# A change to a kernel

A Trainium2 kernel in raw Bass. Each change is traced through the code before it is run; then its result is given, and at the end why.

## The kernel

This version passes the check below. Parts that the changes do not touch are left out, as marked.

~~~python
from contextlib import ExitStack
import numpy as np
import concourse.bass as bass
from concourse import mybir
F32 = mybir.dt.float32
BF16 = mybir.dt.bfloat16
ALU = mybir.AluOpType
ACT = mybir.ActivationFunctionType
AX = mybir.AxisListType
P = 128
TOK = 100
CTX = 1444
HEADS = 16
DH = 8
PAIRS = HEADS // 2
GB = 4
GT = GB * TOK
KC = 121
CHUNKS = -(-CTX // KC)
KLAST = CTX - (CHUNKS - 1) * KC
BLK = 4 * KC
ISQ = float(DH) ** -0.5
SLOT = 64
MROWS = 2
TERMS = 6
K_PART = (0, 0, 0, 1, 1, 2)
Q_PART = (0, 1, 2, 0, 1, 0)
QBLK = CTX // 4
OPEN = 1
COLT = 4
NHALF = PAIRS // COLT
# ... lines 32 to 34 left out
        self.at, self.width = {}, 0
    def add(self, name, n):
        self.at[name] = (self.width, self.width + n)
# ... lines 38 to 43 left out
CONST = Layout()
# ... lines 45 to 61 left out
def build(nc, x, ctx_t, ctx_n, cond_t, weights, cols, rows, const, out, NB, last=99, probe=None):
    NG = NB // GB
    with ExitStack() as top:
        def keep(name, shape, dt=F32):
            return top.enter_context(nc.sbuf_tensor(name, shape, dt))
        X = keep("x_tokens", [TOK, NB, P])
        QT = keep("q_channels", [P, NB * TOK])
        AT = keep("attn_channels", [P, NHALF, NB * TOK])
        MOD = keep("modulation", [P, 16, NB])
        COND = keep("cond", [P, NB])
        C = keep("bias_columns", [P, COLS.width])
        K = keep("constants", [P, CONST.width])
        passed = top.enter_context(nc.semaphore("passed"))
        ctx_in = top.enter_context(nc.semaphore("ctx_in"))
        ident = K[:, CONST["ident"][0]:CONST["ident"][1]]
# ... lines 77 to 79 left out
        class Stage:
# ... lines 81 to 87 left out
            def sb(self, name, shape, dt=F32):
                return self.stack.enter_context(nc.sbuf_tensor(f"{self.name}_{name}", shape, dt))
            def sem(self, name):
                s = self.stack.enter_context(nc.semaphore(f"{self.name}_{name}"))
                self.sems.append(s)
                return s
# ... lines 94 to 105 left out
        class Chain:
            def __init__(self, eng, sem, it, per, own=False):
                self.eng, self.sem, self.it, self.per, self.n, self.own = eng, sem, it, per, 0, own
            def __call__(self, ins):
                self.n += 1
                ins.then_inc(self.sem, 1)
                if self.own:
                    self.eng.wait_ge(self.sem, OPEN + self.it * self.per + self.n)
                    self.eng.sem_inc(passed, 1)
                else:
                    self.eng.wait_ge(self.sem, OPEN + self.it * self.per + self.n)
# ... lines 117 to 119 left out
        with Stage("mods") as st:
            W = st.sb("w", [P, 16 * P])
            SC = st.sb("silu_cond", [P, NB])
# ... lines 123 to 159 left out
        class Norm:
# ... lines 161 to 194 left out
            def tensor(self, pe, g, bank):
                for k in range(GB):
                    pe.wait_ge(self.xn_ready, OPEN + g * GB + k + 1)
                    tr = pe.transpose(bank[:, k * TOK:(k + 1) * TOK], self.xn[:, k, :], ident[0:TOK, 0:TOK])
                tr.then_inc(self.xnT_ready, 1)
            def scalar(self, act, g, bank, scale, shift):
# ... lines 201 to 205 left out
                for k in range(GB):
                    act.activation(self.h[:, k * TOK:(k + 1) * TOK], bank[:, k * TOK:(k + 1) * TOK], ACT.Identity,
                                   scale=scale(g, k), bias=shift(g, k)).then_inc(self.h_ready, 1)
# ... lines 209 to 212 left out
        def pre(name, weights_name, scale, shift, eps, bk, bq):
            with Stage(name) as st:
                nw = 3 if bq else 2
                W = st.sb("w", [P, nw * P])
# ... lines 217 to 222 left out
                with st.block() as block:
# ... lines 224 to 241 left out
                    def _(pe):
                        pe.wait_ge(w_in, OPEN + 16)
                        with pe.Fori(0, NG) as g:
# ... lines 245 to 251 left out
                            for k in range(GB):
                                mm = pe.matmul(ps[0:TOK, 3, k * P:(k + 1) * P], norm.h[:, k * TOK:(k + 1) * TOK],
# ... lines 254 to 267 left out
        class Residual:
# ... lines 269 to 275 left out
            def product(self, pe, g, bank, W):
                for u in range(NHALF):
                    mm = pe.matmul(bank[:, 0:GT], W[:, u * P:(u + 1) * P], AT[:, u, bass.ds(g * GT, GT)],
# ... lines 279 to 289 left out
            def tensor(self, pe, g, bank):
                for k in range(GB):
                    pe.wait_ge(self.y_ready, OPEN + g * GB + k + 1)
                    tr = pe.transpose(bank[0:TOK, k * P:(k + 1) * P], self.y[:, k * TOK:(k + 1) * TOK], ident)
# ... lines 294 to 300 left out
        def mid(name, weights_name, bo, gate, scale, shift, bq):
            with Stage(name) as st:
                W = st.sb("w", [P, 3 * P])
# ... lines 304 to 340 left out
        def post(name, weights_name, bo, scale, shift, b1, b2, gate):
            with Stage(name) as st:
                W = st.sb("w", [P, 10 * P])
# ... lines 344 to 350 left out
                with st.block() as block:
# ... lines 352 to 363 left out
                    def _(pool):
                        norm.gpsimd_init(pool)
                        with pool.Fori(0, NG) as g:
                            norm.gpsimd(pool, g)
                    @block.tensor
                    def _(pe):
                        pe.wait_ge(w_in, OPEN + 16)
                        with pe.Fori(0, NG) as g:
# ... lines 372 to 376 left out
                            for n in range(4):
                                pe.matmul(ps[:, 4 + n, 0:GT], W[:, (2 + n) * P:(3 + n) * P], norm.h[:, :],
                                          start=True, stop=True).then_inc(hid_ps, 1)
                            for n in range(4):
                                pe.wait_ge(hid_ready, OPEN + g * 4 + n + 1)
                                mm = pe.matmul(ps[:, 3, 0:GT], W[:, (6 + n) * P:(7 + n) * P], hid[:, n, :],
                                               start=(n == 0), stop=(n == 3))
                            mm.then_inc(res2.y_ps, 1)
# ... lines 385 to 387 left out
                    def _(act):
                        with act.Fori(0, NG) as g:
                            norm.scalar(act, g, ps[:, 2, :], scale, shift)
                            for n in range(4):
                                act.wait_ge(hid_ps, OPEN + g * 4 + n + 1)
                                act.activation(hid[:, n, :], ps[:, 4 + n, 0:GT], ACT.Gelu_apprx_tanh,
                                               bias=col(b1, n)).then_inc(hid_ready, 1)
        def split_rest(pool, link, parts, rest):
            link(pool.tensor_copy(parts[1], rest))
            link(pool.tensor_tensor(parts[2], rest, parts[1], ALU.subtract))
        def split(pool, link, value, parts, rest):
            link(pool.tensor_copy(parts[0], value))
            link(pool.tensor_tensor(rest, value, parts[0], ALU.subtract))
            split_rest(pool, link, parts, rest)
        def slot_rows(a, j):
            at = a * SLOT + MROWS + j * DH
            return slice(at, at + DH)
        def at(count):
            return OPEN + (max(count, 0) if isinstance(count, int) else count)
        DEN_ROWS = [2 * DH + r % (2 * DH) for r in range(32)]
        NFIN = 6
        def finish(dve, link, o_read, bank, sel, den, b, bv):
            half = bank[:, 0:NHALF * 2 * TOK].rearrange("p (u a q) -> p u a q", u=NHALF, a=2)
            link(dve.tensor_scalar(sel[:, :, :], half[:, :, 0, :], mask[:, 0:1], None, ALU.mult))
            link(dve.scalar_tensor_tensor(sel[:, :, :], half[:, :, 1, :], mask[:, 1:2], sel[:, :, :], ALU.mult, ALU.add))
            dve.sem_inc(o_read, 1)
            link(dve.stream_shuffle(den[:, :, :], sel[:, :, :], DEN_ROWS))
            link(dve.reciprocal(den[:, :, :], den[:, :, :]))
            link(dve.tensor_tensor(sel[:, :, :], sel[:, :, :], den[:, :, :], ALU.mult))
            c0 = COLS[bv][0]
# ... lines 418 to 548 stand in the diff
            link(dve.tensor_copy(mcols[:, :, 0, :], hv))
            link(dve.tensor_tensor(mcols[:, :, 1, :], nmax[:, :].rearrange("q (p a) -> q a p", a=2), hv, ALU.subtract))
        def cross_attend(name, kv, bk, bv, loads_before, normed=False, eps=1e-6, modulated=False):
            spans = [(c * KC, KC if c < CHUNKS - 1 else KLAST) for c in range(CHUNKS)]
            NU = NHALF * CHUNKS
            blocks = [(t * BLK, min(BLK, CTX - t * BLK)) for t in range(3)]
            MAXK = CTX // 3 + 1
            MAXN = 3 * HEADS
            NQPART, NKPART = 4, 6
            NSHIFT = 4
            NV = 4
            NCTX = 32 if normed else 16
            NPACK = 2 * 2 * TERMS * 16
# ... lines 562 to 570 stand in the diff
                return range(upto[u + 1], upto[u + 2])
            with Stage(name) as st:
                ps = st.ps
                kx = [st.sb(f"k_packed{s}", [P, PAIRS, CTX], BF16) for s in range(3)]
                qx = [st.sb(f"q_packed{s}", [P, PAIRS, 2 * TOK], BF16) for s in range(3)]
                kp = [st.sb(f"k_part{i}", [P, CTX], BF16) for i in range(3)]
                qp = [st.sb(f"q_part{i}", [P, TOK], BF16) for i in range(3)]
                v = [st.sb(f"v_and_ones{s}", [KC, CHUNKS, PAIRS, 32]) for s in range(2)]
                krest = st.sb("k_rest", [P, CTX])
                qrest = st.sb("q_rest", [P, TOK])
                prob = st.sb("prob", [KC, 3, 2 * GT])
                zeros = st.sb("zeros", [P, PAIRS, TOK], BF16)
                bmax = st.sb("block_max", [TOK, MAXN])
                nmax = st.sb("minus_max", [TOK, HEADS])
                nmax1 = st.sb("minus_max_part", [TOK, HEADS], BF16)
                mcols = st.sb("shift_columns", [TOK, 2, MROWS, PAIRS])
                mrows = st.sb("shift_rows", [2 * MROWS * PAIRS, TOK], BF16)
                sel = st.sb("own_head", [P, NHALF, TOK])
                den = st.sb("denominators", [P, NHALF, TOK])
                W = st.sb("w", [P, 2 * P])
                xt_one = [st.sb(f"ctx_channels{s}", [P, CTX]) for s in range(1 if normed else 2)]
                xt = xt_one if not normed else xt_one * 2
                prepared, w_in = st.sem("prepared"), st.sem("w_in")
                k_ps, v_ps = st.sem("k_ps"), st.sem("v_ps")
                k1_ready, rest_ready = st.sem("k1_ready"), st.sem("rest_ready")
                qparts_ready, kparts_ready, cleared = st.sem("qparts_ready"), st.sem("kparts_ready"), st.sem("cleared")
                packed_in, shift_in = st.sem("packed_in"), st.sem("shift_in")
                v_ready = st.sem("v_ready")
                max_ps, max_done = st.sem("max_ps"), st.sem("max_done")
                shift_ps, shift_ready, shift_chain = st.sem("shift_ps"), st.sem("shift_ready"), st.sem("shift_chain")
                score_ps, prob_ready, pv_done = st.sem("score_ps"), st.sem("prob_ready"), st.sem("pv_done")
                fin, sums_read = st.sem("fin"), st.sem("sums_read")
                if normed:
# ... lines 604 to 614 left out
                def periods(eng, body):
                    body(-2, -2, False, False, True)
                    body(-1, -1, False, True, True)
                    with eng.Fori(0, (NB - 2) // 6) as i:
                        for r in range(6):
                            body(6 * i + r, r, True, True, True)
                    body(NB - 2, 0, True, True, False)
                    body(NB - 1, 1, True, False, False)
                with st.block() as block:
                    @block.sync
                    def _(sp):
                        weights_in(sp, W, kv, w_in)
                        sp.wait_ge(prepared, OPEN + 9)
                        def period(b, r, now, nxt, prep):
                            n, p = b + 1, b + 2
                            if prep:
                                sp.wait_ge(score_ps, at(b * NU))
                                sp.wait_ge(qparts_ready, at((p + 1) * NQPART))
                                sp.sem_inc(passed, 1)
                                for a in range(2):
                                    for j in range(TERMS):
                                        sp.dma_start(qx[(r + 2) % 3][slot_rows(a, j), :, a * TOK:(a + 1) * TOK],
                                                     qp[Q_PART[j]][a * SLOT:(a + 1) * SLOT, :]).then_inc(packed_in, 16)
# ... lines 638 to 691 left out
                    def _(pe):
                        pe.wait_ge(w_in, OPEN + 16)
                        def period(b, r, now, nxt, prep):
                            n, p = b + 1, b + 2
                            s, o, now_x, next_x = r % 2, 1 - r % 2, r % 3, (r + 1) % 3
                            def scores(u):
                                c, half_ = u // 2, u % 2
                                pe.wait_ge(prob_ready, at(b * NU + max(u - 1, 0)))
                                k0, kn = spans[c]
                                for i in range(4):
                                    pr = 4 * half_ + i
                                    mm = pe.matmul(ps[0:kn, 2 * (u % 2) + i // 2, (i % 2) * 2 * TOK:(i % 2 + 1) * 2 * TOK],
                                                   kx[now_x][:, pr, k0:k0 + kn], qx[now_x][:, pr, :], start=True, stop=True)
                                mm.then_inc(score_ps, 1)
                            def values(u):
                                c, half_ = u // 2, u % 2
                                if u == 0:
                                    pe.wait_ge(sums_read, at(b))
                                pe.wait_ge(prob_ready, at(b * NU + u + 1))
                                kn = spans[c][1]
                                for j in range(COLT):
                                    mm = pe.matmul(ps[32 * j:32 * j + 32, 7, half_ * 2 * TOK:(half_ + 1) * 2 * TOK],
                                                   v[s][0:kn, c, COLT * half_ + j, :], prob[0:kn, u % 3, j * 2 * TOK:(j + 1) * 2 * TOK],
                                                   start=(u == 0), stop=(u == NU - 1), tile_position=(0, 32 * j))
                                mm.then_inc(pv_done, 1)
                            def project_v(t):
                                pe.wait_ge(shift_ready, at(n))
                                pe.wait_ge(k1_ready, at((n + 1) * 3))
                                pe.wait_ge(rest_ready, at((n + 1) * 3))
                                pe.wait_ge(v_ready, at(n * NV + t))
                                if not normed:
# ... lines 723 to 725 left out
                                for c in range(4 * t, 4 * t + 4):
                                    k0, kn = spans[c]
                                    mm = pe.matmul(ps[0:kn, WORK, (c % 4) * P:(c % 4 + 1) * P], xt[o][:, k0:k0 + kn],
                                                   W[:, P:2 * P], start=True, stop=True)
                                mm.then_inc(v_ps, 1)
                            def turn(t):
                                pe.wait_ge(v_ready, at((n + 1) * NV))
                                pe.wait_ge(xt_ready, at(p * 3 + t))
                                pe.wait_ge(xn_ready, at(p * CHUNKS + 4 * t + 4))
                                for c in range(4 * t, 4 * t + 4):
                                    kn = spans[c][1]
                                    tr = pe.transpose(ps[:, WORK, (c % 4) * KC:(c % 4) * KC + kn],
                                                      xn[0:kn, c, :], ident[0:kn, 0:kn])
                                tr.then_inc(xnT_ps, 1)
                            def project_k(t):
                                if normed:
                                    pe.wait_ge(xt_ready, at((p + 1) * 3))
                                else:
                                    pe.wait_ge(ctx_in, loads_before + (p + 1) * NCTX)
                                    pe.wait_ge(v_ready, at((n + 1) * NV))
# ... lines 746 to 750 left out
                            def maximum(m):
                                h, t = m // 3, m % 3
                                if m == 0:
                                    pe.wait_ge(packed_in, at((n + 1) * NPACK))
                                    pe.wait_ge(cleared, at((n + 1) * 2))
                                pe.wait_ge(max_done, at(n * MAXN + max(m - 1, 0)))
                                pr, a, k0 = h // 2, h % 2, t * (CTX // 3)
                                pe.matmul(ps[0:TOK, MAXB + m % 2, 0:MAXK], qx[next_x][:, pr, a * TOK:(a + 1) * TOK],
                                          kx[next_x][:, pr, k0:k0 + MAXK], start=True, stop=True).then_inc(max_ps, 1)
                            def turn_shift():
                                pe.wait_ge(shift_chain, at((n + 1) * NSHIFT))
                                pe.wait_ge(v_ready, at((n + 1) * NV))
                                if prep:
                                    pe.wait_ge(k1_ready, at((p + 1) * 3))
                                    pe.wait_ge(rest_ready, at((p + 1) * 3))
                                pe.transpose(ps[0:2 * MROWS * PAIRS, WORK, 0:TOK],
                                             mcols[:, :, :, :].rearrange("q a i p -> q (a i p)"), ident[0:TOK, 0:TOK]).then_inc(shift_ps, 1)
                            for u in range(-1, NU):
                                ms = maxima_of(u) if nxt else ()
                                if now and u == 0:
                                    pe.wait_ge(shift_in, at(n * 32))
                                if now and u >= 0:
# ... lines 773 to 780 stand in the diff
                                    project_v(u - V_AT)
                                if prep and normed and T_AT <= u < T_AT + 3:
                                    turn(u - T_AT)
                                if prep and u in K_AT:
# ... lines 785 to 792 stand in the diff
                        act.wait_ge(prepared, OPEN + 9)
                        def period(b, r, now, nxt, prep):
                            n, p = b + 1, b + 2
                            s, o, now_x, next_x = r % 2, 1 - r % 2, r % 3, (r + 1) % 3
                            for u in range(-1, NU):
                                if now and u >= 0:
                                    kn = spans[u // 2][1]
                                    act.wait_ge(score_ps, at(b * NU + u + 1))
                                    act.wait_ge(pv_done, at(b * NU + max(u - 2, 0)))
                                    act.activation(prob[0:kn, u % 3, :].rearrange("p (i c) -> p i c", i=2),
                                                   ps[0:kn, 2 * (u % 2):2 * (u % 2) + 2, 0:GT], ACT.Exp, scale=ISQ).then_inc(prob_ready, 1)
                                if nxt and V_AT <= u < V_AT + 3:
                                    t = u - V_AT
                                    act.wait_ge(pv_done, at(b * NU))
                                    for c0, m, kn in [((0, 4, KC),), ((4, 4, KC),), ((8, 3, KC), (11, 1, KLAST))][t]:
                                        act.wait_ge(v_ps, at(n * 3 + t + 1))
                                        act.activation(v[o][0:kn, c0:c0 + m, :, 0:2 * DH],
                                                       ps[0:kn, WORK, (c0 % 4) * P:(c0 % 4 + m) * P].rearrange(
                                                           "p (c i d) -> p c i d", c=m, i=PAIRS), ACT.Copy).then_inc(v_ready, 1)
                                if prep and u == CLEAR_AT:
                                    act.wait_ge(score_ps, at(b * NU))
# ... lines 814 to 825 stand in the diff
                                if prep and normed and T_AT <= u < T_AT + 3:
                                    t = u - T_AT
                                    k0, kn = blocks[t]
                                    act.wait_ge(v_ps, at((n + 1) * 3))
                                    act.wait_ge(xnT_ps, at(p * 3 + t + 1))
                                    act.sem_inc(passed, 1)
                                    if modulated:
                                        act.activation(xt[s][:, k0:k0 + kn], ps[:, WORK, 0:kn], ACT.Identity,
                                                       scale=MOD[:, 14, bass.ds(p, 1)], bias=MOD[:, 15, bass.ds(p, 1)]).then_inc(xt_ready, 1)
                                    else:
                                        act.activation(xt[s][:, k0:k0 + kn], ps[:, WORK, 0:kn], ACT.Copy).then_inc(xt_ready, 1)
                                if prep and u in K_AT:
                                    t = K_AT.index(u)
                                    k0, kn = blocks[t]
                                    act.wait_ge(packed_in, at(p * NPACK))
                                    act.wait_ge(k_ps, at(p * 3 + t + 1))
                                    act.activation(kp[0][:, k0:k0 + kn], ps[:, WORK, 0:kn], ACT.Identity,
# ... lines 843 to 845 left out
                    def _(dve):
                        if normed:
                            dve.memset(mv[:, :, :], 0.0).then_inc(mv_zero, 1)
                            dve.wait_ge(mv_zero, OPEN + 1)
                        for s in range(2):
                            dve.memset(kx[s][:, :, :], 1.0).then_inc(prepared, 1)
                        def period(b, r, now, nxt, prep):
                            n, p = b + 1, b + 2
                            for u in range(-1, NU):
                                for m in maxima_of(u) if nxt else ():
                                    dve.wait_ge(max_ps, at(n * MAXN + m + 1))
                                    dve.tensor_reduce(bmax[:, m:m + 1], ps[0:TOK, MAXB + m % 2, 0:MAXK], AX.X, ALU.max).then_inc(max_done, 1)
                                if prep and normed and STATS_AT <= u < STATS_AT + 3:
                                    t = u - STATS_AT
                                    dve.wait_ge(ctx_in, loads_before + (p + 1) * NCTX)
                                    for c in range(4 * t, 4 * t + 4):
                                        kn = spans[c][1]
                                        dve.bn_stats(stats[0:kn, c, :], xn[0:kn, c, :]).then_inc(stats_done, 1)
                                    for c in range(4 * t, 4 * t + 4):
                                        kn = spans[c][1]
                                        dve.wait_ge(stats_done, at(p * 2 * CHUNKS + 8 * t + 4))
                                        dve.sem_inc(passed, 1)
                                        dve.bn_aggr(mv[0:kn, c, :], stats[0:kn, c, :]).then_inc(stats_done, 1)
# ... lines 869 to 875 stand in the diff
                                if prep and u - 1 in K_AT:
                                    t = K_AT.index(u - 1)
                                    k0, kn = blocks[t]
                                    dve.wait_ge(k1_ready, at(p * 3 + t + 1))
                                    dve.wait_ge(kparts_ready, at(p * NKPART))
                                    dve.scalar_tensor_tensor(krest[:, k0:k0 + kn], ps[:, WORK, 0:kn], col(bk), kp[0][:, k0:k0 + kn],
                                                             ALU.add, ALU.subtract).then_inc(rest_ready, 1)
                            if nxt:
                                link = Chain(dve, shift_chain, n, NSHIFT)
                                dve.wait_ge(max_done, at((n + 1) * MAXN))
                                link(dve.tensor_reduce(nmax[:, :], bmax[:, :].rearrange("q (h t) -> q h t", t=3), AX.X, ALU.max, negate=True))
                                shift_columns(dve, link, nmax, nmax1, mcols)
                                assert link.n == NSHIFT
                                dve.wait_ge(shift_ps, at(n + 1))
                                dve.wait_ge(shift_in, at(n * 32))
                                dve.tensor_copy(mrows[:, :], ps[0:2 * MROWS * PAIRS, WORK, 0:TOK]).then_inc(shift_ready, 1)
                            if now:
                                dve.wait_ge(pv_done, at(n * NU))
                                flink = Chain(dve, fin, b, NFIN)
                                finish(dve, flink, sums_read, ps[:, 7, :], sel, den, b, bv)
                                assert flink.n == NFIN
                        periods(dve, period)
        def pre2():
            with Stage("pre2") as st:
                W = st.sb("w", [P, 2 * P])
                w_in = st.sem("w_in")
                norm = Norm(st, "ln", 1e-5)
                q = st.sb("q", [P, GT])
                q_ps, q_ready, qk_ps, qk_out = st.sem("q_ps"), st.sem("q_ready"), st.sem("qk_ps"), st.sem("qk_out")
                ps = st.ps
                with st.block() as block:
# ... lines 907 to 910 left out
                    def _(dve):
                        with dve.Fori(0, NG) as g:
                            norm.vector(dve, g)
                            dve.wait_ge(norm.h_ready, OPEN + (g + 1) * GB)
                            dve.tensor_copy(KT[:, bass.ds(g * GT, GT)], norm.h[:, :]).then_inc(qk_out, 1)
                            dve.wait_ge(qk_ps, OPEN + g + 1)
                            dve.tensor_copy(QT[:, bass.ds(g * GT, GT)], ps[:, 2, 0:GT]).then_inc(qk_out, 1)
                    @block.gpsimd
                    def _(pool):
                        norm.gpsimd_init(pool)
                        with pool.Fori(0, NG) as g:
                            norm.gpsimd(pool, g)
                    @block.tensor
                    def _(pe):
                        pe.wait_ge(w_in, OPEN + 16)
                        with pe.Fori(0, NG) as g:
                            norm.tensor(pe, g, ps[:, 0, :])
                            pe.wait_ge(norm.h_ready, OPEN + (g + 1) * GB)
                            pe.matmul(ps[:, 1, 0:GT], W[:, 0:P], norm.h[:, :], start=True, stop=True).then_inc(q_ps, 1)
                            pe.wait_ge(q_ready, OPEN + g + 1)
                            pe.matmul(ps[:, 2, 0:GT], W[:, P:2 * P], q[:, :], start=True, stop=True).then_inc(qk_ps, 1)
                    @block.scalar
                    def _(act):
                        with act.Fori(0, NG) as g:
# ... lines 935 to 937 left out
                            act.sem_inc(passed, 1)
                            act.activation(q[:, :], ps[:, 1, 0:GT], ACT.Copy).then_inc(q_ready, 1)
        def attend2():
            scale = float(P) ** -0.5
            with Stage("attend2") as st:
# ... lines 943 to 946 left out
                prob = st.sb("prob", [TOK, CTX])
                probn = st.sb("prob_normal", [TOK, CTX])
                probT = st.sb("prob_turned", [KC, CHUNKS, TOK])
                mx = st.sb("minus_max", [TOK, 3])
                nm = st.sb("shift", [TOK, 1])
                den = st.sb("den", [TOK, 3])
# ... lines 953 to 955 left out
                q_ready, score_ps, chain = st.sem("q_ready"), st.sem("score_ps"), st.sem("chain")
                prob_ready, norm_ready, norm_chain = st.sem("prob_ready"), st.sem("norm_ready"), st.sem("norm_chain")
# ... lines 958 to 960 left out
                with st.block() as block:
# ... lines 962 to 973 left out
                    def _(pe):
                        with pe.Fori(0, NB) as b:
# ... lines 976 to 981 left out
                            for t in range(3):
                                pe.wait_ge(norm_ready, OPEN + b * 3 + t + 1)
                                for c in range(4 * t, 4 * t + 4):
                                    tr = pe.transpose(ps[0:rows_of[c], 3 + t, (c % 4) * TOK:(c % 4 + 1) * TOK],
# ... lines 986 to 989 left out
                            for c in range(CHUNKS):
                                if c % 4 == 0:
                                    pe.wait_ge(turned_ready, OPEN + (b * 4 + (c // 4 + 1 if c < 8 else 4)))
                                mm = pe.matmul(ps[:, 6, 0:TOK], xn[0:rows_of[c], c, :], probT[0:rows_of[c], c, :],
# ... lines 994 to 1031 left out
        def experts():
# ... lines 1033 to 1036 left out
            with Stage("experts") as st:
                ps = st.ps
                W = st.sb("w", [P, a])
# ... lines 1040 to 1064 left out
                with st.block() as block:
# ... lines 1066 to 1112 left out
                    def _(pe):
                        pe.wait_ge(w_in, OPEN + 32)
                        def over_inputs(o, w0, width, dst_cols=None):
                            for i in range(3):
                                mm = pe.matmul(o, W[:, w0 + i * width:w0 + i * width + P], comb[:, i, :], start=(i == 0), stop=(i == 2))
# ... lines 1118 to 1166 left out
        def pre3():
            with Stage("pre3") as st:
                W = st.sb("w", [P, P])
# ... lines 1170 to 1203 left out
        def post3():
            with Stage("post3") as st:
                W = st.sb("w", [P, 2 * P])
# ... lines 1207 to 1246 left out
        KT = V0 = None
# ... lines 1248 to 1272 left out
    groups = {
        "mod": cat(L0["ada_w"], L1["W_mod"], L3["Wss_q"], L3["Wss_kv"]),
        "pre0": cat(L0["qkv_w"][:, P:2 * P][:, PERM], L0["qkv_w"][:, 2 * P:], L0["qkv_w"][:, :P][:, PERM]),
        "mid0": cat(*halves(L0["self_o_w"]), L0["q_w"][:, PERM]),
        "kv0": cat(L0["kv_w"][:, :P][:, PERM], L0["kv_w"][:, P:]),
        "post0": cat(*halves(L0["cross_o_w"]), L0["mlp_w1"], *blocks(L0["mlp_w2"])),
# ... lines 1279 to 1310 left out
    own = (lane[:, None] // DH % 2 == np.arange(2)[None, :])
# ... lines 1312 to 1334 left out
~~~

## The check

Each version is built for the chip and then run in the instruction-level simulator with its race detector on. The run must end, and the outputs must be finite and agree with the reference within bounds. A version can fail by a data race, a semaphore race, a deadlock, NaN or inf, wrong values, a read of memory that it has not written, or a refusal by the build. The simulator fills memory that was never written with NaN and refuses most reads of bytes that still belong to an earlier tile.

## Change 1, to the kernel above

~~~diff
--- before.py
+++ after.py
@@ -418,131 +418,163 @@
             link(dve.tensor_tensor(AT[:, :, bass.ds(b * TOK, TOK)], sel[:, :, :],
                                    C[:, c0:c0 + NHALF].rearrange("p (u o) -> p u o", o=1).to_broadcast([P, NHALF, TOK]), ALU.add))
         def self_attend(name, bv):
-            NU = NHALF
-            MAXN = 4
+            NU = GB * NHALF
+            MAXN = GB * 4
             NPART = 8
+            NPACK = (2 + 2 * 2 * TERMS) * 16
+            SUMS = 4
             with Stage(name) as st:
                 ps = st.ps
-                kx = st.sb("k_packed", [P, PAIRS, TOK], BF16)
-                qx = st.sb("q_packed", [P, PAIRS, 2 * TOK], BF16)
-                kp = [st.sb(f"k_part{i}", [P, TOK], BF16) for i in range(3)]
-                qp = [st.sb(f"q_part{i}", [P, TOK], BF16) for i in range(3)]
-                krest = st.sb("k_rest", [P, TOK])
-                qrest = st.sb("q_rest", [P, TOK])
-                v = st.sb("v_and_ones", [TOK, PAIRS, 32])
-                prob = st.sb("prob", [TOK, 2, 2 * GT])
-                nmax = st.sb("minus_max", [TOK, HEADS])
-                nmax1 = st.sb("minus_max_part", [TOK, HEADS], BF16)
-                mcols = st.sb("shift_columns", [TOK, 2, MROWS, PAIRS])
-                mrows = st.sb("shift_rows", [2 * MROWS * PAIRS, TOK], BF16)
+                kx = [st.sb(f"k_packed{s}", [P, PAIRS, GB, TOK], BF16) for s in range(2)]
+                qx = [st.sb(f"q_packed{s}", [P, PAIRS, GB, 2 * TOK], BF16) for s in range(2)]
+                kp = [st.sb(f"k_part{i}", [P, GT], BF16) for i in range(3)]
+                qp = [st.sb(f"q_part{i}", [P, GT], BF16) for i in range(3)]
+                krest = st.sb("k_rest", [P, GT])
+                qrest = st.sb("q_rest", [P, GT])
+                zeros = st.sb("zeros", [MROWS, PAIRS, GT], BF16)
+                v = st.sb("v_and_ones", [TOK, GB, PAIRS, 32])
+                prob = st.sb("prob", [TOK, 3, 2 * GT])
+                nmax = st.sb("minus_max", [TOK, GB, HEADS])
+                nmax1 = st.sb("minus_max_part", [TOK, GB, HEADS], BF16)
+                mcols = st.sb("shift_columns", [TOK, GB, 2, MROWS, PAIRS])
+                mrows = st.sb("shift_rows", [2 * MROWS * PAIRS, GT], BF16)
                 sel = st.sb("own_head", [P, NHALF, TOK])
                 den = st.sb("denominators", [P, NHALF, TOK])
                 prepared = st.sem("prepared")
-                parts_ready, cleared = st.sem("parts_ready"), st.sem("cleared")
+                parts_ready = st.sem("parts_ready")
                 packed_in, shift_in = st.sem("packed_in"), st.sem("shift_in")
                 v_ready = st.sem("v_ready")
                 max_ps, max_done = st.sem("max_ps"), st.sem("max_done")
                 shift_ps, shift_ready, shift_chain = st.sem("shift_ps"), st.sem("shift_ready"), st.sem("shift_chain")
                 score_ps, prob_ready, pv_done = st.sem("score_ps"), st.sem("prob_ready"), st.sem("pv_done")
-                fin = st.sem("fin")
+                fin, sums_read = st.sem("fin"), st.sem("sums_read")
+                def groups(eng, body):
+                    with eng.Fori(0, NG // 2) as i:
+                        for s in range(2):
+                            body(2 * i + s, s)
                 with st.block() as block:
                     @block.sync
                     def _(sp):
-                        sp.wait_ge(prepared, OPEN + 3)
-                        with sp.Fori(0, NB) as b:
-                            sp.wait_ge(score_ps, OPEN + b * NU)
-                            sp.wait_ge(parts_ready, OPEN + (b + 1) * NPART)
+                        sp.wait_ge(prepared, OPEN + 6)
+                        def pack(g, s):
+                            sp.wait_ge(score_ps, at((g - 1) * NU))
+                            sp.wait_ge(parts_ready, at((g + 1) * NPART))
                             sp.sem_inc(passed, 1)
                             for a in range(2):
-                                for j in range(TERMS):
-                                    sp.dma_start(qx[slot_rows(a, j), :, a * TOK:(a + 1) * TOK],
-                                                 qp[Q_PART[j]][a * SLOT:(a + 1) * SLOT, :]).then_inc(packed_in, 16)
+                                sp.dma_start(qx[s][a * SLOT:a * SLOT + MROWS, :, :, a * TOK:(a + 1) * TOK],
+                                             zeros[:, :, :]).then_inc(packed_in, 16)
                             for a in range(2):
                                 for j in range(TERMS):
-                                    sp.dma_start(kx[slot_rows(a, j), :, :],
+                                    sp.dma_start(qx[s][slot_rows(a, j), :, :, a * TOK:(a + 1) * TOK],
+                                                 qp[Q_PART[j]][a * SLOT:(a + 1) * SLOT, :]).then_inc(packed_in, 16)
+                                    sp.dma_start(kx[s][slot_rows(a, j), :, :, :],
                                                  kp[K_PART[j]][a * SLOT:(a + 1) * SLOT, :]).then_inc(packed_in, 16)
-                            sp.wait_ge(shift_ready, OPEN + b + 1)
+                        def shift(g, s):
+                            sp.wait_ge(shift_ready, at(g + 1))
                             for a in range(2):
                                 n = MROWS * PAIRS
-                                sp.dma_start(qx[a * SLOT:a * SLOT + MROWS, :, a * TOK:(a + 1) * TOK],
+                                sp.dma_start(qx[s][a * SLOT:a * SLOT + MROWS, :, :, a * TOK:(a + 1) * TOK],
                                              mrows[a * n:(a + 1) * n, :]).then_inc(shift_in, 16)
+                        for s in range(2):
+                            pack(s, s)
+                        with sp.Fori(0, NG // 2 - 1) as i:
+                            for s in range(2):
+                                shift(2 * i + s, s)
+                                pack(2 * i + s + 2, s)
+                        for s in range(2):
+                            shift(NG - 2 + s, s)
                     @block.gpsimd
                     def _(pool):
-                        pool.memset(kx[:, :, :], 1.0).then_inc(prepared, 1)
-                        pool.memset(qx[:, :, :], 0.0).then_inc(prepared, 1)
-                        pool.memset(v[:, :, :], 1.0).then_inc(prepared, 1)
-                        with pool.Fori(0, NB) as b:
-                            link = Chain(pool, parts_ready, b, NPART, own=True)
-                            pool.wait_ge(packed_in, OPEN + b * 2 * 2 * TERMS * 16)
+                        pool.memset(zeros[:, :, :], 0.0).then_inc(prepared, 1)
+                        for s in range(2):
+                            pool.memset(kx[s][:, :, :, :], 1.0).then_inc(prepared, 1)
+                        pool.memset(v[:, :, :, :], 1.0).then_inc(prepared, 1)
+                        with pool.Fori(0, NG) as g:
+                            link = Chain(pool, parts_ready, g, NPART, own=True)
+                            pool.wait_ge(packed_in, OPEN + g * NPACK)
                             pool.sem_inc(passed, 1)
-                            split(pool, link, QT[:, bass.ds(b * TOK, TOK)], [t[:, :] for t in qp], qrest[:, :])
-                            split(pool, link, KT[:, bass.ds(b * TOK, TOK)], [t[:, :] for t in kp], krest[:, :])
+                            split(pool, link, QT[:, bass.ds(g * GT, GT)], [t[:, :] for t in qp], qrest[:, :])
+                            split(pool, link, KT[:, bass.ds(g * GT, GT)], [t[:, :] for t in kp], krest[:, :])
                             assert link.n == NPART
                     @block.tensor
                     def _(pe):
-                        with pe.Fori(0, NB) as b:
-                            pe.wait_ge(prob_ready, OPEN + b * NU)
-                            pe.wait_ge(v_ready, OPEN + b + 1)
-                            pe.wait_ge(packed_in, OPEN + (b + 1) * 2 * 2 * TERMS * 16)
-                            pe.wait_ge(cleared, OPEN + (b + 1) * 2)
+                        def group(g, s):
+                            pe.wait_ge(packed_in, at((g + 1) * NPACK))
+                            pe.wait_ge(prob_ready, at(g * NU))
                             for n in range(MAXN):
+                                if n >= 4:
+                                    pe.wait_ge(max_done, at(g * MAXN + n - 3))
+                                k = n // 4
                                 for i in range(4):
-                                    p, a = (4 * n + i) // 2, i % 2
-                                    mm = pe.matmul(ps[0:TOK, n, i * TOK:(i + 1) * TOK],
-                                                   qx[:, p, a * TOK:(a + 1) * TOK], kx[:, p, :],
+                                    h = 4 * (n % 4) + i
+                                    p, a = h // 2, h % 2
+                                    mm = pe.matmul(ps[0:TOK, n % 4, i * TOK:(i + 1) * TOK],
+                                                   qx[s][:, p, k, a * TOK:(a + 1) * TOK], kx[s][:, p, k, :],
                                                    start=True, stop=True)
                                 mm.then_inc(max_ps, 1)
-                            pe.wait_ge(shift_chain, OPEN + (b + 1) * 3)
-                            pe.transpose(ps[0:2 * MROWS * PAIRS, 4, 0:TOK],
-                                         mcols[:, :, :, :].rearrange("q a i p -> q (a i p)"), ident[0:TOK, 0:TOK]).then_inc(shift_ps, 1)
-                            pe.wait_ge(shift_in, OPEN + (b + 1) * 32)
-                            for n in range(NU):
-                                for i in range(4):
-                                    p = 4 * n + i
-                                    mm = pe.matmul(ps[0:TOK, 2 * n + i // 2, (i % 2) * 2 * TOK:(i % 2 + 1) * 2 * TOK],
-                                                   kx[:, p, :], qx[:, p, :], start=True, stop=True)
-                                mm.then_inc(score_ps, 1)
-                            pe.wait_ge(fin, OPEN + b * NFIN)
-                            for n in range(NU):
-                                pe.wait_ge(prob_ready, OPEN + b * NU + n + 1)
-                                for j in range(COLT):
-                                    mm = pe.matmul(ps[32 * j:32 * j + 32, 7, n * 2 * TOK:(n + 1) * 2 * TOK], v[:, COLT * n + j, :],
-                                                   prob[:, n, j * 2 * TOK:(j + 1) * 2 * TOK],
-                                                   start=True, stop=True, tile_position=(0, 32 * j))
-                                mm.then_inc(pv_done, 1)
+                            pe.wait_ge(shift_chain, at((g + 1) * 3))
+                            pe.wait_ge(sums_read, at(g * GB))
+                            for k in range(GB):
+                                tr = pe.transpose(ps[0:2 * MROWS * PAIRS, SUMS, k * TOK:(k + 1) * TOK],
+                                                  mcols[:, k, :, :, :].rearrange("q a i p -> q (a i p)"), ident[0:TOK, 0:TOK])
+                            tr.then_inc(shift_ps, 1)
+                            pe.wait_ge(v_ready, at(g + 1))
+                            pe.wait_ge(shift_in, at((g + 1) * 32))
+                            for n in range(NU + 1):
+                                if n < NU:
+                                    k, half_ = n // 2, n % 2
+                                    pe.wait_ge(prob_ready, at(g * NU + max(n - 1, 0)))
+                                    for i in range(4):
+                                        mm = pe.matmul(ps[0:TOK, 2 * half_ + i // 2, (i % 2) * 2 * TOK:(i % 2 + 1) * 2 * TOK],
+                                                       kx[s][:, 4 * half_ + i, k, :], qx[s][:, 4 * half_ + i, k, :], start=True, stop=True)
+                                    mm.then_inc(score_ps, 1)
+                                if n >= 1:
+                                    k, half_ = (n - 1) // 2, (n - 1) % 2
+                                    pe.wait_ge(prob_ready, at(g * NU + n))
+                                    for j in range(COLT):
+                                        mm = pe.matmul(ps[32 * j:32 * j + 32, SUMS + k, half_ * 2 * TOK:(half_ + 1) * 2 * TOK],
+                                                       v[:, k, COLT * half_ + j, :], prob[:, (n - 1) % 3, j * 2 * TOK:(j + 1) * 2 * TOK],
+                                                       start=True, stop=True, tile_position=(0, 32 * j))
+                                    mm.then_inc(pv_done, 1)
+                        groups(pe, group)
                     @block.scalar
                     def _(act):
-                        act.wait_ge(prepared, OPEN + 3)
-                        with act.Fori(0, NB) as b:
-                            act.wait_ge(pv_done, OPEN + b * NU)
+                        act.wait_ge(prepared, OPEN + 6)
+                        with act.Fori(0, NG) as g:
+                            act.wait_ge(pv_done, OPEN + g * NU)
                             act.sem_inc(passed, 1)
-                            act.activation(v[:, :, 0:2 * DH], V0[:, bass.ds(b, 1), :].rearrange("p o (i c) -> p (o i) c", i=PAIRS),
+                            act.activation(v[:, :, :, 0:2 * DH],
+                                           V0[:, bass.ds(g * GB, GB), :].rearrange("p k (i c) -> p k i c", i=PAIRS),
                                            ACT.Copy).then_inc(v_ready, 1)
                             for n in range(NU):
-                                act.wait_ge(score_ps, OPEN + b * NU + n + 1)
-                                act.activation(prob[:, n, :].rearrange("p (i c) -> p i c", i=2),
-                                               ps[0:TOK, 2 * n:2 * n + 2, 0:GT], ACT.Exp, scale=ISQ).then_inc(prob_ready, 1)
+                                act.wait_ge(score_ps, OPEN + g * NU + n + 1)
+                                act.wait_ge(pv_done, OPEN + (g * NU + max(n - 2, 0)))
+                                act.activation(prob[:, n % 3, :].rearrange("p (i c) -> p i c", i=2),
+                                               ps[0:TOK, 2 * (n % 2):2 * (n % 2) + 2, 0:GT], ACT.Exp, scale=ISQ).then_inc(prob_ready, 1)
                     @block.vector
                     def _(dve):
-                        dve.wait_ge(prepared, OPEN + 3)
-                        with dve.Fori(0, NB) as b:
-                            dve.wait_ge(score_ps, OPEN + b * NU)
-                            for a in range(2):
-                                dve.memset(qx[a * SLOT:a * SLOT + MROWS, :, a * TOK:(a + 1) * TOK], 0.0).then_inc(cleared, 1)
+                        for s in range(2):
+                            dve.memset(qx[s][:, :, :, :], 0.0).then_inc(prepared, 1)
+                        with dve.Fori(0, NG) as g:
                             for n in range(MAXN):
-                                dve.wait_ge(max_ps, OPEN + b * MAXN + n + 1)
-                                dve.tensor_reduce(nmax[:, 4 * n:4 * n + 4], ps[0:TOK, n, 0:GT].rearrange("p (h k) -> p h k", h=4),
+                                dve.wait_ge(max_ps, OPEN + g * MAXN + n + 1)
+                                dve.tensor_reduce(nmax[:, n // 4, 4 * (n % 4):4 * (n % 4) + 4],
+                                                  ps[0:TOK, n % 4, 0:GT].rearrange("p (h k) -> p h k", h=4),
                                                   AX.X, ALU.max, negate=True).then_inc(max_done, 1)
-                            link = Chain(dve, shift_chain, b, 3)
-                            dve.wait_ge(max_done, OPEN + (b + 1) * MAXN)
-                            shift_columns(dve, link, nmax, nmax1, mcols)
-                            dve.wait_ge(shift_ps, OPEN + b + 1)
-                            dve.wait_ge(shift_in, OPEN + b * 32)
-                            dve.tensor_copy(mrows[:, :], ps[0:2 * MROWS * PAIRS, 4, 0:TOK]).then_inc(shift_ready, 1)
-                            dve.wait_ge(pv_done, OPEN + (b + 1) * NU)
-                            flink = Chain(dve, fin, b, NFIN)
-                            finish(dve, flink, passed, ps[:, 7, :], sel, den, b, bv)
-                            assert flink.n == NFIN
+                            link = Chain(dve, shift_chain, g, 3)
+                            dve.wait_ge(max_done, OPEN + (g + 1) * MAXN)
+                            link(dve.tensor_copy(nmax1[:, :, :], nmax[:, :, :]))
+                            hv = nmax1[:, :, :].rearrange("q k (p a) -> q k a p", a=2)
+                            link(dve.tensor_copy(mcols[:, :, :, 0, :], hv))
+                            link(dve.tensor_tensor(mcols[:, :, :, 1, :], nmax[:, :, :].rearrange("q k (p a) -> q k a p", a=2), hv, ALU.subtract))
+                            dve.wait_ge(shift_ps, OPEN + g + 1)
+                            dve.wait_ge(shift_in, OPEN + g * 32)
+                            dve.tensor_copy(mrows[:, :], ps[0:2 * MROWS * PAIRS, SUMS, 0:GT]).then_inc(shift_ready, 1)
+                            flink = Chain(dve, fin, g, GB * NFIN)
+                            for k in range(GB):
+                                dve.wait_ge(pv_done, OPEN + (g * NU + 2 * k + 2))
+                                finish(dve, flink, sums_read, ps[:, SUMS + k, :], sel, den, g * GB + k, bv)
+                            assert flink.n == GB * NFIN
         def shift_columns(dve, link, nmax, nmax1, mcols):
             link(dve.tensor_copy(nmax1[:, :], nmax[:, :]))
             hv = nmax1[:, :].rearrange("q (p a) -> q a p", a=2)
@@ -562,9 +594,10 @@
             WORK = 4
             MAXB = 5
             AHEAD = 4
-            STATS_AT, X_AT, V_AT = -1, 3, -1
-            T_AT = X_AT
+            STATS_AT, V_AT = -1, -1
+            X_AT, T_AT = 2, 3
             K_AT = range(T_AT + 3, T_AT + 9, 2) if normed else range(V_AT + 4, V_AT + 10, 2)
+            LAG = 2
             CLEAR_AT = 1
             def maxima_of(u):
                 upto = [0] + [min(AHEAD + 2 * x, MAXN) for x in range(NU + 1)]
@@ -773,8 +806,8 @@
                                     scores(u)
                                 for m in ms[:1]:
                                     maximum(m)
-                                if now and u >= 1:
-                                    values(u - 1)
+                                if now and u >= LAG:
+                                    values(u - LAG)
                                 for m in ms[1:]:
                                     maximum(m)
                                 if nxt and V_AT <= u < V_AT + 3:
@@ -785,8 +818,8 @@
                                     project_k(K_AT.index(u))
                             if nxt:
                                 turn_shift()
-                            if now:
-                                values(NU - 1)
+                            for u in range(NU - LAG, NU) if now else ():
+                                values(u)
                         periods(pe, period)
                     @block.scalar
                     def _(act):
@@ -814,12 +847,12 @@
                                     for a in range(2):
                                         rows_ = slice(a * SLOT, a * SLOT + MROWS)
                                         act.activation(qx[(r + 2) % 3][rows_, :, a * TOK:(a + 1) * TOK], zeros[rows_, :, :], ACT.Copy).then_inc(cleared, 1)
-                                if prep and normed and u == X_AT - 1:
+                                if prep and normed and u == X_AT:
                                     act.wait_ge(rstd_ready, at(p + 1))
-                                if prep and normed and X_AT - 1 <= u < X_AT + 2:
+                                if prep and normed and X_AT <= u < X_AT + 3:
                                     act.wait_ge(xshift_ready, at(p + 1))
                                     act.sem_inc(passed, 1)
-                                    for c in range(4 * (u - X_AT + 1), 4 * (u - X_AT + 1) + 4):
+                                    for c in range(4 * (u - X_AT), 4 * (u - X_AT) + 4):
                                         kn = spans[c][1]
                                         act.activation(xn[0:kn, c, :], xn[0:kn, c, :], ACT.Identity, scale=rstd[0:kn, c:c + 1],
                                                        bias=xshift[0:kn, c:c + 1]).then_inc(xn_ready, 1)
@@ -869,7 +902,7 @@
                                     if t == 2:
                                         dve.wait_ge(stats_done, at((p + 1) * 2 * CHUNKS))
                                         dve.tensor_scalar(ve[:, :], mv[:, :, 1], eps, None, ALU.add).then_inc(var_ready, 1)
-                                if prep and normed and u == X_AT - 1:
+                                if prep and normed and u == X_AT:
                                     dve.wait_ge(xn_ready, at(p * CHUNKS))
                                     dve.wait_ge(rstd_ready, at(p + 1))
                                     dve.scalar_tensor_tensor(xshift[:, :], mv[:, :, 0], -1.0, rstd[:, :], ALU.mult, ALU.mult).then_inc(xshift_ready, 1)
~~~

### Trace

1. Hunks in order.
 - `self_attend` now works by groups of GB=4 items. `NU`=8, `MAXN`=16, `NPACK`=26*16=416, `SUMS`=4. `kx`, `qx` become two slots; `zeros`, three `prob` slots and `sums_read` are new; `cleared` goes.
 - Its sync, gpsimd, tensor, scalar and vector programs are rewritten. Banks 0-3 hold maxima and scores, bank 4 the turned shift, banks 4-7 the sums of items 0-3.
 - `cross_attend`: `X_AT` 3→2, `T_AT`=3, `LAG`=2.
 - PE: `values(u - 1)` becomes `values(u - LAG)`, with a two-turn tail.
 - ACT and DVE: `X_AT - 1` becomes `X_AT`.

2. Space. The new stage per partition: kx 2*6400, qx 2*12800, kp and qp 4800, rests 3200, zeros 6400, v 4096, prob 9600, smaller ones about 3300: near 70 KB. `cross_attend` holds 69312 for `kx` alone, 24576 for `v`, 9600 for `qx` and 8664 for `kp`, so with the rest it is well above that. KT and V0 add 912*NB bytes, about 29 KB if NB is 32. The stage stays the smaller one.

3. `prepared`. Pool adds 1 (zeros) + 2 (kx) + 1 (v), DVE 2 (qx): 6. SP and ACT wait `OPEN + 6`, the whole sum, so the mix of two engines is harmless. PE has no such wait, but its first reads follow `packed_in`, whose DMAs SP issues after the 6.

4. Does `packed_in` allow a later group's DMAs to fill an earlier wait? SP runs pack(0), pack(1) back to back. pack(1) waits `parts_ready` at 2*8=16; pool makes counts 9-16 only after `pool.wait_ge(packed_in, OPEN + g * NPACK)` with g=1, i.e. all 416 of pack(0). The zero DMAs come after that wait too. One pack in flight at a time. The count per pack is 2 + 2*6*2 = 26 DMAs, as NPACK says. The same pool wait guards the single `kp` and `qp` against overwriting.

5. Slot reuse. pack(2) into slot 0 waits `score_ps` at (2-1)*8=8: group 0's eight scores, the last readers of that slot, are done (matmuls complete in order, per the Trainium skill's TensorE page). pack(0) has at(-8), clamped to OPEN; pack(1) at(0). The last, pack(NG-1), waits (NG-2)*8.

6. Are the shift rows written twice without order? pack zeroes rows 0:2 and 64:66; shift(g) rewrites them. shift waits `shift_ready`, which the DVE copy raises after `shift_ps`, after the PE passed `packed_in` and issued all maxima before the transposes. So the zero writes landed and the maxima have read them. The next zeroing of the slot follows scores that waited `shift_in`. Two shifts cannot share the count: the copy of group g+1 first waits `shift_in` at (g+1)*32.

7. DMA forms. `qx[s][slot_rows(a, j), :, :, a*TOK:...]` is [8,8,4,100] from `qp` [64,400]; zeros are [2,8,400] into [2,8,4,100]; mrows [16,400] into the same. Element counts are 25600, 6400, 6400 on both sides, and order (pair, k, q) agrees with a GT-wide source. The earlier [8,8,100] from [64,100] was already an unequal-shape copy; the new destination has one dimension more. Whether the builder bounds DMA dimensions is not stated by the Trainium skill, so this stays a residual risk, not a finding. Partitions step in dim 0 only; dtypes are equal, which suits SP.

8. Maxima. n=0..3 write banks 0-3 after `prob_ready` at g*8, so the previous exps have read them. n=4 waits `max_done` g*16+1 (reduce 0, bank 0); n=9 waits +6 (reduce 5, bank 1); n=15 waits +12 (reduce 11, bank 3). Head 4*(n%4)+i and item n//4 match `nmax[:, n // 4, ...]`.

9. Shift. `hv` is [q,k,a,p], three free dimensions, as is `mcols[:, :, :, 0, :]`; the skill's DVE operand page gives tensor_tensor three 3-D patterns, and partitions are counted apart from the step/count pairs, so the operands fit. PE waits `shift_chain` (g+1)*3 and `sums_read` g*4 before writing bank 4. Chain waits after each op. `mcols` is rewritten only after DVE's previous `shift_ps` wait.

10. Scores. n=0 on banks 0,1: `shift_chain` follows DVE's wait for all 16 reduces. n=1 takes banks 2,3, equally free; n=2 waits `prob_ready` +1 (exp 0 read banks 0,1); n=7 waits +6 (exp 5 read 2,3). Exp n waits `pv_done` n-2, so values 0..n-3 left slot n%3. Trip n=3: values 0 done, slot 0 free. PE issues values(n-1) after scores(n); exp n needs only values up to n-3, so no cycle.

11. Bank 4 clash between mrows copy and values? PE's `shift_in` (g+1)*32 comes after the copy. Values of item k write bank 4+k; `finish` waits `pv_done` g*8+2k+2, both halves, so PE has moved to the next bank. The next group's writes wait `sums_read` (g+1)*4, raised after two chained reads per item. half_=1's start flag clears bits only of a finished half; nothing accumulates across them. `flink` counts 4*6=24, as its period and assert say.

12. `v`: ACT waits `pv_done` g*8 before rewriting; the copy leaves the ones columns; PE waits `v_ready` g+1. The operand has three free dimensions, like the cross stage's copy.

13. Deadlock search: SP is shift0, pack2, shift1, pack3. pack2 needs group 0's scores, which need shift0 and ACT; neither needs SP further. shift1 needs group 1's maxima from pack1, already issued. DVE finishes group 0 before reducing group 1, and PE only waits for it. The pairing by `NG // 2` drops a group if NG is odd; NB is not printed. `(NB - 2) // 6` with NB a multiple of 4 permits 8, 20, 32; only 20 gives an odd NG, and nothing printed shows it.

14. Cross renames: ACT's xn turns were 2,3,4 and remain 2,3,4; DVE's xshift stays at 2; T_AT stays 3, so K_AT is unchanged. Any use of `X_AT` in the left-out lines is not visible.

15. LAG. At u PE does scores(u) (needs exp u-2), then values(u-2) (needs exp u-2). Exp u needs values up to u-3, issued at u-1. u=23: values(21), tail 22, 23; exp 23 needs values 0..20. Three prob slots suffice: exp u overwrites the slot of values(u-3). Accumulation over bank 7 keeps u order. `turn_shift` precedes the tail but needs DVE maxima, not `pv_done`; DVE waits `pv_done` only afterwards. The tail loop is empty when `now` is false.

16. Weighing: no printed line leaves an access unordered, and no count disagrees. The riskiest new access is the reuse of bank 4 for the shift and then for item 0's sums; `pe.wait_ge(shift_in, at((g + 1) * 32))` and the `sums_read` wait close it. What remains is the four-dimensional DMA destination and the parity of NG. The forecast is a pass.

Verdict before the run: it passes the check (chance of passing: 75 in 100).

### Result

The version passed the check.

## Why change 1 passed

A near version failed with a semaphore race:

~~~text
SemaphoreRace: Pool (I-663) waits for semaphore $122 self0_packed_in >= 417, which can be met by SP (I-487) (incremented it to 17), SP (I-488) (incremented it to 33), SP (I-491) (incremented it to 49), SP (I-492) (incremented it to 65), SP (I-493) (incremented it to 81), SP (I-494) (incremented it to 97), SP (I-495) (incremented it to 113), SP (I-496) (incremented it to 129), SP (I-497) (incremented it to 145), SP (I-498) (incremented it to 161), SP (I-499) (incremented it to 177), SP (I-500) (incremented it to 193), SP (I-501) (incremented it to 209), SP (I-502) (incremented it to 225), SP (I-503) (incremented it to 241), SP (I-504) (incremented it to 257), SP (I-505) (incremented it to 273 [cut]
~~~

From that version to this one:

~~~diff
--- before.py
+++ after.py
@@ -459,9 +459,9 @@
                         def pack(g, s):
                             sp.wait_ge(score_ps, at((g - 1) * NU))
+                            sp.wait_ge(parts_ready, at((g + 1) * NPART))
+                            sp.sem_inc(passed, 1)
                             for a in range(2):
                                 sp.dma_start(qx[s][a * SLOT:a * SLOT + MROWS, :, :, a * TOK:(a + 1) * TOK],
                                              zeros[:, :, :]).then_inc(packed_in, 16)
-                            sp.wait_ge(parts_ready, at((g + 1) * NPART))
-                            sp.sem_inc(passed, 1)
                             for a in range(2):
                                 for j in range(TERMS):
~~~

The weak place is `packed_in`: every pack raises this one semaphore 26 times by 16, or 416, and Pool waits for that total before it rewrites the single `qp` and `kp` buffers. With `OPEN` = 1, its wait at g=1 is for 417.

In the near version the two zero DMAs of `pack(g, s)` stood before `sp.wait_ge(parts_ready, at((g + 1) * NPART))`. For g=1 the `score_ps` wait asks only for `OPEN`. SP could therefore issue the two zero DMAs of pack 1, worth 32 counts, while pack 0 was in flight, and 417 could be met by a mix of the two. The message names that wait and a cut list of SP increments. The step from I-488 to I-491 likely marks the wait and `sem_inc` between the zero DMAs and the rest.

Here the wait stands first. At g=1 it asks for 17, and Pool's counts 9 to 16 come only after Pool has passed `pool.wait_ge(packed_in, OPEN + g * NPACK)`. So no increment of pack 1 can exist before that wait is met. The rule that a wait must not be satisfiable by different increments comes from the message. The Trainium skill's DMA page gives the chip's side: two DMAs in flight on one semaphore can fill the count before the first has landed.

The trace in hindsight. The forecast was right. Step 4 decides it: it asks exactly the near version's question and closes it with the `parts_ready` wait and Pool's `packed_in` wait. Its counts hold: 2 + 2*6*2 = 26 DMAs, 416 in all; its 16 is 17 once `at` adds `OPEN`. Step 16 ranked bank 4 as riskiest, while the near run failed on `packed_in`.

The result settles step 7's doubt on the four-dimensional DMA destination and, for the NB that was tested, step 13's on the parity of NG. Step 2's 912*NB and its NB of 32, step 13's NB values and step 14's unseen uses of `X_AT` rest on left-out lines or guesses.

To carry over. When a change lets a DMA queue run a group ahead on one counting semaphore whose consumer waits for each group's total, check that every DMA raising it, added clears included, stands after a wait that proves either that the consumer has passed the previous group's total or that all the increments in that total have been made.
